# Mixture-of-experts feed-forward with shared experts and a gated stencil update

A Trainium2 kernel in raw Bass, and a series of changes to it. Each change is traced through the code, then its result is given.

The kernel runs 2 preliminary passes, 22 expert passes over routed units of 8, 4 or 2 sample slots, and 32 shared passes, each cut into 8 chunks of the hidden width. Tensor computes a first product per chunk into the `hbank` ring and, `LAG` trips later, a second product into the four `acc` banks, while scalar and vector split operands into high and low F32R parts. gpsimd streams raw expert weights into `RW`, and sync loads samples, stores expert outputs from `EO` to `eo_d`, and reads them back for the gates and the residual. Tensor, scalar and vector follow the same chunk order, and counting semaphores such as `w_hi`, `w_lo`, `t_prod`, `t_free`, `acc_done`, `acc_free` and `eo_out` order the engines. The buffers allocated after `early` closes, among them `QQ` and `OT`, share bytes with the expert weight buffers.

## The inputs

The reference program's inputs, by name, type and shape:

~~~text
x: float32 [128, 64, 256]
itok_B_0_2: int32 [128]
condB_zX: float32 [128]
condB_zY: float32 [128]
condB_zR: float32 [128]
L0_cond_wi: float32 [5, 256, 1024]
L0_cond_wo: float32 [5, 1024, 256]
L0_cond_swi: float32 [2, 256, 1024]
L0_cond_swo: float32 [2, 1024, 256]
L0_cond_g1: float32 [768, 256]
L0_cond_g2: float32 [256, 3]
~~~

## The kernel

This version passes the check below. Parts that the changes do not touch are left out, as marked.

~~~python
from contextlib import ExitStack
import concourse.bass as bass
from concourse import mybir
F32 = mybir.dt.float32
F32R = mybir.dt.float32r
I32 = mybir.dt.int32
ALU = mybir.AluOpType
ACT = mybir.ActivationFunctionType
AX_X = mybir.AxisListType.X
NS, S, D, F, E = 128, 64, 256, 1024, 5
NC = F // 128
NBIG, NSMALL, NTINY = 13, 5, 4
NU = NBIG + NSMALL + NTINY
NSLOT = 8 * NBIG + 4 * NSMALL + 2 * NTINY
UNIT_ORDER = "BBTBBSBTBSBBTBSBSBTBSB"
UNIT_SIZE = {"B": 8, "S": 4, "T": 2}
SLOT_BASE = {"B": 0, "S": 8 * NBIG, "T": 8 * NBIG + 4 * NSMALL}
UNITS = [(SLOT_BASE[_k] + UNIT_SIZE[_k] * UNIT_ORDER[:_i].count(_k), UNIT_SIZE[_k]) for _i, _k in enumerate(UNIT_ORDER)]
NT = NS // 8
HRING = 3
NH = 4
LAG = 2
ROWS_AT = 3
LAST_ORDER = (0, 3, 1, 2)
PRE, EXP, SH = "pre", "exp", "sh"
PASSES = ([(PRE, i) for i in range(2)] + [(EXP, u) for u in range(NU)] +
          [(SH, 2 * t + b) for t in range(NT) for b in range(2)])
FIRST = 2 + NU
NP = len(PASSES)
CHUNKS = [(n, c) for n in range(NP) for c in range(NC)]
G = len(CHUNKS)
def width(n):
    kind, i = PASSES[n]
    return 128 if kind == PRE else 512 if kind == SH else S * UNITS[i][1]
def blocks(n):
    return width(n) // 128
def tile_of(n):
    kind, i = PASSES[n]
    return 0 if kind == PRE else 1 + i if kind == EXP else 1 + NU + i // 2
def block_order(n):
    return LAST_ORDER if n == NP - 1 else range(blocks(n))
ACC = {}
for _n in range(NP):
    for _j in block_order(_n):
        ACC[_n, _j] = len(ACC) + 1
def acc_before(n, j):
    return max([ACC[m, j] for m in range(n) if (m, j) in ACC], default=0)
def tile_parts(n, c):
    if n == 0 or n >= FIRST - 1:
        return []
    tile = tile_of(n) + 1
    big = UNITS[tile - 1][1] == 8
    if c == (4 if n == 1 else 3):
        return [(tile, 0 if big else None)]
    return [(tile, 1)] if c == (5 if n == 1 else 6) and big else []
T_ORDER = ["counts"]
for _n, _c in CHUNKS:
    if (_n, _c) == (0, ROWS_AT):
        T_ORDER.append("rows")
    T_ORDER += tile_parts(_n, _c)
    if (_n, _c) == (2, 6):
        T_ORDER.append("gate s")
    if (_n, _c) == (FIRST, 6):
        T_ORDER.append("gate e")
    if (_n, _c) == (FIRST, 7):
        T_ORDER.append("hidden")
    if (_n, _c) == (FIRST + 1, 0):
        T_ORDER.append("logits")
    if (_n, _c) == (FIRST + 1, 1):
        T_ORDER.append("spread")
T_AT = {key: i + 1 for i, key in enumerate(T_ORDER)}
XT_ORDER = [key for key in T_ORDER if isinstance(key, tuple)]
XT_AT = {key: i + 1 for i, key in enumerate(XT_ORDER)}
def next_tile(n, c):
    if c != 4 or n < FIRST - 1 or n >= NP - 2:
        return None
    if n == FIRST - 1:
        return 0
    t, b = PASSES[n][1] // 2, PASSES[n][1] % 2
    return t + 1 if b == 1 else None
LAST_PASS = {tile_of(n): n for n in range(NP)}
def tile_last(tile):
    return (tile, 1) if (tile, 1) in T_AT else (tile, None)
FIRST_CUTS = {(0, 3): (0, 0), (0, 4): (0, 2), (0, 5): (0, 1), (0, 6): (0, 3), (0, 7): (1, 0), (1, 1): (1, 1), (1, 5): (2, 0),
              (1, 6): (2, 2), (2, 1): (2, 1), (2, 2): (2, 3), (2, 4): (1, 3), (2, 7): (1, 2)}
def cuts_at(n, c):
    out = [FIRST_CUTS[n, c]] if (n, c) in FIRST_CUTS else []
    at = {2: 0, 4: 2} if 2 <= n < 1 + NU and UNITS[n - 2][1] == 2 else {2: 0, 4: 2, 5: 1, 7: 3}
    if 2 <= n < 1 + NU and c in at:
        out.append((n + 1, at[c]))
    if 3 <= n <= 1 + NU and UNITS[n - 3][1] == 2 and c < 2:
        out.append((n, 1 + 2 * c))
    return out
def low_parts_at(n, c):
    if n < 2:
        return cuts_at(n, c)
    return cuts_at(n, c - 1) if c else cuts_at(n - 1, NC - 1) if n > 2 else []
CUT_ORDER = [k for n, c in CHUNKS for k in cuts_at(n, c)]
CUT_HI = {k: i + 1 for i, k in enumerate(CUT_ORDER)}
CUT_LO = CUT_HI
def slots_of(u):
    return UNITS[u]
class Tally:
    def __init__(self, sem):
        self.sem = sem
        self.n = 0
    def up(self, k=1):
        self.n += k
        return self.sem, k
def cond_resid_program(nc, x, itok, zx, zy, zr, wi, wo, swi, swo, g1, g2, out):
    eo_d = nc.dram_tensor("eo_scratch", (NS + NSLOT, S, D), F32, kind="Internal").ap()
    ctx = ExitStack()
    with ctx:
        def sb(name, shape, dt=F32, c=ctx):
            return c.enter_context(nc.sbuf_tensor(name, shape, dt))
        def sem(name):
            return ctx.enter_context(nc.semaphore(name))
        SWH = [sb(f"swh{i}", [128, 2, F], F32R) for i in range(2)]
        SWL = [sb(f"swl{i}", [128, 2, F], F32R) for i in range(2)]
        SWO = [sb(f"swo{i}", [128, NC, 2 * D], F32R) for i in range(2)]
        HH = sb("hh", [128, NH, 512], F32R)
        HL = sb("hl", [128, NH, 512], F32R)
        XH = [sb(f"xh{i}", [128, 1024], F32R) for i in range(2)]
        XL = [sb(f"xl{i}", [128, 1024], F32R) for i in range(2)]
        XF = sb("xf", [128, 2, 128])
        HF = sb("hf", [128, NH, 128])
        XS = [sb(f"xs{i}", [128, 4, D]) for i in range(2)]
        EO = [sb(f"eo{i}", [128, 4, D]) for i in range(2)]
        ident = sb("ident", [128, 128])
        ltri = sb("ltri", [128, 128])
        ones = sb("ones", [128, 128])
        rowi = sb("rowi", [128, NSLOT])
        b8 = sb("b8", [128, 128])
        outdef = sb("outdef", [1, NSLOT])
# ... lines 135 to 153 left out
        WB = sb("wb", [128, 6, NT])
        NZ = sb("nz", [128, NT])
        C2 = sb("c2", [128, NT])
        with ExitStack() as early:
            EWH = [sb(f"ewh{i}", [128, 2, F], F32R, early) for i in range(2)]
            EWL = [sb(f"ewl{i}", [128, 2, F], F32R, early) for i in range(2)]
            EWO = [sb(f"ewo{i}", [128, NC, 2 * D], F32R, early) for i in range(2)]
            RW = [sb(f"rw{i}", [128, 1024], F32, early) for i in range(4)]
        EI = [sb(f"ei{i}", [128, 4, D]) for i in range(2)]
        Y = [sb(f"y{i}", [128, 6, D]) for i in range(2)]
        SS = sb("ss", [128, 4, D])
        QQ = sb("qq", [128, 4, D])
        OT = [sb(f"ot{i}", [128, 4, D]) for i in range(2)]
# ... lines 167 to 172 left out
        hbank = [ctx.enter_context(nc.psum_tensor(f"hbank{i}", [128, 512], F32)) for i in range(HRING)]
        tbank = ctx.enter_context(nc.psum_tensor("tbank", [128, 512], F32))
        acc = [ctx.enter_context(nc.psum_tensor(f"acc{i}", [128, 512], F32)) for i in range(4)]
# ... lines 176 to 180 left out
        acc_hi = sem("acc_hi")
        acc_free = sem("acc_free")
        t_prod = sem("t_prod")
        t_hi = sem("t_hi")
# ... lines 185 to 188 left out
        u_in = [sem(f"u_in{p}") for p in range(4)]
        w_hi = sem("w_hi")
        w_lo = sem("w_lo")
        xb_in = [sem(f"xb_in{i}") for i in range(2)]
        xz_done = sem("xz_done")
        xt_hi = sem("xt_hi")
        xt_lo = sem("xt_lo")
        x_in = [sem(f"x_in{i}") for i in range(2)]
        eo_out = [sem(f"eo_out{i}") for i in range(2)]
        dve_seq = sem("dve_seq")
        quad = sem("quad")
        gate_exp = sem("gate_exp")
        consts = sem("consts")
        lapx = sem("lapx")
        itok_in = sem("itok_in")
        z_in = sem("z_in")
        g_in = sem("g_in")
        e0_in = sem("e0_in")
        ei_in = [sem(f"ei_in{i}") for i in range(2)]
        halo_in = [sem(f"halo_in{i}") for i in range(2)]
        o_out = [sem(f"o_out{i}") for i in range(2)]
        XB, XZ = RW[0:2], RW[2]
        def unit_cols(a):
            return a[:].rearrange("p (k n) -> p k n", k=2)
        def tile_cols(a, k):
            return a[:].rearrange("p (j k n) -> p j k n", j=4, k=2)[:, :, k, :]
        def col(a):
            return a.rearrange("(p a) -> p a", a=1)
        def weights(n):
            kind, i = PASSES[n]
            if kind == EXP:
                return EWH[i % 2], EWL[i % 2], EWO[i % 2]
            return SWH[i % 2], SWL[i % 2], SWO[i % 2]
        def weight_set(n):
            kind, i = PASSES[n]
            return 2 + i if kind == EXP else i % 2
        def raw(ws, p):
            flat = (QQ, OT[0], EO[1], EO[0])[p][:].rearrange("q j d -> q (j d)") if ws == 1 else RW[p][:]
            return flat.rearrange("q (k f) -> q k f", k=2) if p < 2 else flat.rearrange("q (c d) -> q c d", c=4)
        def cut_parts(ws, p):
            wh, wl, woc = weights(ws)
            if p < 2:
                return wh[:, :, p * 512:(p + 1) * 512], wl[:, :, p * 512:(p + 1) * 512]
            cs = slice((p - 2) * 4, (p - 1) * 4)
            return woc[:, cs, 0:D], woc[:, cs, D:2 * D]
        def cut_done(ws, p):
            return w_lo, CUT_LO[ws, p]
        def piece_src(a, b, p):
            return a[:, :, p * 512:(p + 1) * 512] if p < 2 else b[:, (p - 2) * 4:(p - 1) * 4, :]
        def h_free(g):
            n, c = CHUNKS[g]
            if c == NC - 1:
                return acc_done, ACC[n, list(block_order(n))[-1]]
            return h_used, g + 1 - n
        def inner(t):
            return Y[t % 2][:, 1:5, :]
        def out_rows(a, t):
            return a[8 * t:8 * t + 8, :, :].rearrange("b (p j) d -> (b p) (j d)", j=4)
        x_slot = [0, 0]
        X_VAL = {}
        for tile in range(1 + NU + NT):
            x_slot[tile % 2] += 16 * (slots_of(tile - 1)[1] if 1 <= tile <= NU else 1)
            X_VAL[tile] = x_slot[tile % 2]
        st_slot = [0, 0]
        ST_VAL = {}
        for u in range(NU):
            st_slot[u % 2] += 16 * slots_of(u)[1]
            ST_VAL[u] = st_slot[u % 2]
        AT = {}
        block = ctx.enter_context(nc.Block())
        @block.vector
        def _(e):
            V = Tally(dve_seq)
            def T(i):
                return tmp[:, i:i + 1]
            e.memset(cols[:, 1:2], 1.0).then_inc(*V.up())
            e.memset(firsts[:, :, 0:1], 0.0).then_inc(*V.up())
            e.wait_ge(consts, 1)
            e.tensor_scalar(pid[:, 1:2], pid[:, 0:1], 7, None, ALU.bitwise_and).then_inc(*V.up())
            e.tensor_scalar(pid[:, 2:3], pid[:, 0:1], 3, None, ALU.logical_shift_right).then_inc(*V.up())
# ... lines 269 to 280 left out
            e.wait_ge(dve_seq, V.n)
            e.wait_ge(consts, 3)
            e.tensor_scalar(oneh[:], rowi[:, 0:E], cols[:, 2:3], None, ALU.is_equal).then_inc(*V.up())
            AT["oneh"] = V.n
# ... lines 285 to 288 left out
            e.wait_ge(x0_prod, 1)
            e.tensor_copy(XF[:].rearrange("p k n -> p (k n)"), acc[1][:, 0:256]).then_inc(x0_done, 1)
            e.wait_ge(t_free, T_AT["counts"])
            for a in range(3):
# ... lines 293 to 301 left out
            def first_units():
# ... lines 303 to 313 left out
                e.tensor_scalar(T(4), T(3), 4.0, None, ALU.mult).then_inc(*V.up())
                e.tensor_scalar(alone, alone, -1.0, float(NSLOT // 2 - 1), ALU.mult, ALU.add).then_inc(*V.up())
                e.wait_ge(dve_seq, V.n)
                e.tensor_scalar(base, tbl[:, 12, :], T(4), None, ALU.add).then_inc(*V.up())
# ... lines 318 to 325 left out
            def own_pair():
                e.wait_ge(dve_seq, V.n)
                e.scalar_tensor_tensor(T(5), my_base, pair, my_alone, ALU.add, ALU.subtract).then_inc(*V.up())
                e.scalar_tensor_tensor(T(6), pair, my_big, my_shift, ALU.is_lt, ALU.mult).then_inc(*V.up())
                e.scalar_tensor_tensor(T(7), pair, -2.0, rank, ALU.mult, ALU.add).then_inc(*V.up())
                e.wait_ge(dve_seq, V.n)
                e.scalar_tensor_tensor(T(8), pair, my_small, T(5), ALU.is_lt, ALU.mult).then_inc(*V.up())
                e.wait_ge(dve_seq, V.n)
                e.scalar_tensor_tensor(T(9), T(8), T(6), my_alone, ALU.add, ALU.add).then_inc(*V.up())
            def own_slot():
                e.wait_ge(dve_seq, V.n)
                e.scalar_tensor_tensor(T(10), T(9), 2.0, T(7), ALU.mult, ALU.add).then_inc(*V.up())
                e.wait_ge(dve_seq, V.n)
                e.tensor_scalar(msel[:], rowi[:], T(10), None, ALU.is_equal).then_inc(*V.up())
                AT["msel"] = V.n
            def slot_table():
                e.wait_ge(t_prod, T_AT["rows"])
                e.tensor_copy(rowf[:].rearrange("p a n -> p (a n)"), tbank[0:1, 0:2 * NSLOT]).then_inc(*V.up())
                e.tensor_copy(tab[:, 2, :], tbank[0:1, 2 * NSLOT:3 * NSLOT]).then_inc(t_free, 1)
                e.wait_ge(dve_seq, V.n)
                e.tensor_copy(tab[:, 0, :], rowf[:, 0, :]).then_inc(*V.up())
                AT["samples"] = V.n
                e.wait_ge(consts, 7)
                e.scalar_tensor_tensor(rowf[:, 1, :], rowf[:, 1, :], 0.5, outdef[:],
                                       ALU.is_lt, ALU.mult).then_inc(*V.up())
                e.wait_ge(dve_seq, V.n)
                e.tensor_tensor(tab[:, 1, :], rowf[:, 0, :], rowf[:, 1, :], ALU.add).then_inc(*V.up())
                AT["targets"] = V.n
            def tile_low(tile, k):
                hi, lo = unit_cols(XH[tile % 2]), unit_cols(XL[tile % 2])
                e.wait_ge(t_hi, XT_AT[tile, k])
                if k is None:
                    w = S * UNITS[tile - 1][1]
                    e.tensor_tensor(lo[:, :, 0:w], tbank[:, 0:2 * w].rearrange("p (k n) -> p k n", k=2),
                                    hi[:, :, 0:w].bitcast(F32), ALU.subtract).then_inc(t_free, 1)
                else:
                    e.tensor_tensor(lo[:, k, :], tbank[:], hi[:, k, :].bitcast(F32),
                                    ALU.subtract).then_inc(t_free, 1)
            def turn_tile(t):
                if t == 0:
                    e.wait_ge(*cut_done(1 + NU, 2))
                else:
                    e.wait_ge(xt_lo, t)
                e.wait_ge(xb_in[t % 2], 256 * (t // 2 + 1))
                e.transpose(XZ[:], XB[t % 2][:]).then_inc(xz_done, 1)
            def tile_low_whole(t):
                tile = 1 + NU + t
                e.wait_ge(xt_hi, t + 1)
                e.tensor_tensor(XL[tile % 2][:], XZ[:], XH[tile % 2][:].bitcast(F32), ALU.subtract).then_inc(xt_lo, 1)
            def gate_masks():
                e.tensor_scalar(mask16[:], rowi[:, 0:NT], pidf[:, 2:3], None, ALU.is_equal).then_inc(*V.up())
                e.tensor_scalar(selb[:], b8[:], pidf[:, 1:2], None, ALU.is_equal).then_inc(*V.up())
                e.wait_ge(z_in, 48)
                e.wait_ge(dve_seq, V.n)
                for a in range(3, 6):
                    e.tensor_scalar(wx[:, a, :], mask16[:], vals[:, a:a + 1], None, ALU.mult).then_inc(*V.up())
# ... lines 382 to 423 left out
            def evacuate(n):
                kind, i = PASSES[n]
                if kind == PRE:
                    e.wait_ge(acc_done, ACC[n, 0])
                    e.tensor_copy(S01[:, i, :], acc[0][:, 0:D]).then_inc(acc_free, 1)
                    return
                for j in block_order(n):
                    e.wait_ge(acc_hi, ACC[n, j] - 2)
                    if kind == EXP:
                        dst = EO[i % 2][:, j, :]
                        e.tensor_tensor(dst, acc[j][:, D:2 * D], dst, ALU.add).then_inc(acc_free, 1)
                    else:
                        t, b = i // 2, i % 2
                        dst = EO[b][:, j, :]
                        e.scalar_tensor_tensor(dst, acc[j][:, D:2 * D], WB[:, 1 + b, t:t + 1], dst,
                                               ALU.mult, ALU.add).then_inc(acc_free, 1)
                    if n == NP - 1:
                        y = inner(NT - 1)[:, j, :]
                        e.wait_ge(acc_free, ACC[n, j])
                        e.wait_ge(dve_seq, V.n)
                        e.tensor_tensor(y, y, EO[1][:, j, :], ALU.add).then_inc(*V.up())
                        AT["last", j] = V.n
            def cut_low(ws, p):
                hi, lo = cut_parts(ws, p)
                e.wait_ge(w_hi, CUT_HI[ws, p])
                e.tensor_tensor(lo, raw(ws, p), hi.bitcast(F32), ALU.subtract).then_inc(w_lo, 1)
            def residual(t):
                tile = 1 + NU + t
                e.wait_ge(ei_in[t % 2], 16 * (t // 2 + 1))
                e.wait_ge(x_in[tile % 2], X_VAL[tile])
                e.wait_ge(dve_seq, V.n)
                e.scalar_tensor_tensor(inner(t), EI[t % 2][:], WB[:, 0, t:t + 1], XS[tile % 2][:],
                                       ALU.mult, ALU.add).then_inc(*V.up())
                AT["residual", t] = V.n
            def add_shared(t, b):
                n = FIRST + 2 * t + b
                e.wait_ge(acc_free, ACC[n, 3])
                e.wait_ge(dve_seq, V.n)
                e.tensor_tensor(inner(t), inner(t), EO[b][:], ALU.add).then_inc(*V.up())
                AT["shared", t, b] = V.n
            def lap_x(t):
                y = inner(t)
                e.wait_ge(dve_seq, V.n)
                e.tensor_tensor(SS[:, :, 1:D - 1], y[:, :, 0:D - 2], y[:, :, 2:D], ALU.add).then_inc(*V.up())
                e.tensor_scalar(SS[:, :, 0:D:D - 1], y[:, :, 1:D:D - 3], 2.0, None, ALU.mult).then_inc(*V.up())
            def react(t):
                e.wait_ge(quad, t + 1)
                e.wait_ge(dve_seq, V.n)
                e.tensor_tensor(QQ[:], QQ[:], inner(t), ALU.mult).then_inc(*V.up())
            def add_x(t):
                e.wait_ge(dve_seq, V.n)
                e.scalar_tensor_tensor(QQ[:], SS[:], WB[:, 3, t:t + 1], QQ[:], ALU.mult,
                                       ALU.add).then_inc(*V.up())
            def lap_y(t):
                y = Y[t % 2]
                e.wait_ge(halo_in[t % 2], 96 * (t // 2 + 1))
                e.wait_ge(dve_seq, V.n)
                e.tensor_tensor(SS[:], y[:, 0:4, :], y[:, 2:6, :], ALU.add).then_inc(*V.up())
            def result(t):
                if t >= 2:
                    e.wait_ge(o_out[t % 2], 16 * (t // 2))
                e.wait_ge(dve_seq, V.n)
                e.scalar_tensor_tensor(OT[t % 2][:], SS[:], WB[:, 4, t:t + 1], QQ[:], ALU.mult,
                                       ALU.add).then_inc(*V.up())
                AT["result", t] = V.n
            def last_tile(t):
                y = inner(t)
                e.wait_ge(quad, NT - 1 + 2)
                e.wait_ge(dve_seq, V.n)
                e.tensor_tensor(QQ[:, 0:4:3, :], QQ[:, 0:4:3, :], y[:, 0:4:3, :], ALU.mult).then_inc(*V.up())
                e.wait_ge(quad, NT - 1 + 4)
                e.tensor_tensor(QQ[:, 1:3, :], QQ[:, 1:3, :], y[:, 1:3, :], ALU.mult).then_inc(*V.up())
                e.wait_ge(lapx, 8)
                add_x(t)
                lap_y(t)
                e.wait_ge(o_out[t % 2], 16 * (t // 2))
                e.wait_ge(dve_seq, V.n)
                for a in range(2):
                    js = slice(2 * a, 2 * a + 2)
                    e.scalar_tensor_tensor(OT[t % 2][:, js, :], SS[:, js, :], WB[:, 4, t:t + 1], QQ[:, js, :],
                                           ALU.mult, ALU.add).then_inc(*V.up())
                    AT["result", t, a] = V.n
            for g in range(G + LAG):
                n, c = CHUNKS[g] if g < G else (NP, g - G)
                if (n, c) == (0, ROWS_AT):
                    slot_table()
                if g < G:
                    for tile, k in tile_parts(n, c):
                        tile_low(tile, k)
                    if next_tile(n, c) is not None:
                        turn_tile(next_tile(n, c))
                    if next_tile(n, c - 1) is not None:
                        tile_low_whole(next_tile(n, c - 1))
                if (n, c) == (2, 6):
                    e.wait_ge(t_prod, T_AT["gate s"])
                    e.tensor_copy(gT[:, 2:6, :].rearrange("p a n -> p (a n)"), tbank[:]).then_inc(t_free, 1)
                if (n, c) == (FIRST, 3):
                    gate_masks()
                if (n, c) == (FIRST, 6):
                    e.wait_ge(t_prod, T_AT["gate e"])
                    e.tensor_copy(gT[:, 0:2, :].rearrange("p a n -> p (a n)"), tbank[:, 0:256]).then_inc(t_free, 1)
                if (n, c) == (FIRST, 7):
                    e.wait_ge(t_prod, T_AT["hidden"])
# ... lines 527 to 542 left out
                if g < G:
                    for ws, p in low_parts_at(n, c):
                        cut_low(ws, p)
                if FIRST <= n < NP:
                    t, b = PASSES[n][1] // 2, PASSES[n][1] % 2
# ... lines 548 to 558 left out
                        if c == 4:
                            add_x(t - 1)
                        if c == 5:
                            lap_y(t - 1)
                        if c == 6:
                            result(t - 1)
            last_tile(NT - 1)
        @block.tensor
        def _(e):
            e.wait_ge(consts, 4)
            e.wait_ge(dve_seq, AT["oneh"])
            e.matmul(tbank[:, 0:E], ltri[:], oneh[:], start=True, stop=True)
            e.matmul(tbank[:, E:2 * E], ones[:], oneh[:], start=True, stop=True).then_inc(t_prod, 1)
            e.wait_ge(consts, 5)
            e.wait_ge(x_in[0], X_VAL[0])
            e.transpose(acc[1][:, 0:128], XS[0][:, 0, 0:128], ident[:])
            e.transpose(acc[1][:, 128:256], XS[0][:, 0, 128:256], ident[:]).then_inc(x0_prod, 1)
            def slot_rows():
                e.wait_ge(t_free, T_AT["rows"] - 1)
                e.wait_ge(dve_seq, AT["msel"])
                for a in range(2):
                    e.matmul(tbank[0:1, a * NSLOT:(a + 1) * NSLOT], cols[:, a:a + 1], msel[:], start=True, stop=True)
                e.matmul(tbank[0:1, 2 * NSLOT:3 * NSLOT], cols[:, 2:3], msel[:], start=True,
                         stop=True).then_inc(t_prod, 1)
            def transposes(tile, k):
                src = XS[tile % 2]
                e.wait_ge(t_free, T_AT[tile, k] - 1)
                e.wait_ge(x_in[tile % 2], X_VAL[tile])
                if k is None:
                    js = UNITS[tile - 1][1] // 2
                    for kk in range(2):
                        for j in range(js):
                            at = (kk * js + j) * 128
                            i = e.transpose(tbank[:, at:at + 128], src[:, j, kk * 128:(kk + 1) * 128], ident[:])
                    i.then_inc(t_prod, 1)
                    return
                for j in range(3):
                    e.transpose(tbank[:, j * 128:(j + 1) * 128], src[:, j, k * 128:(k + 1) * 128], ident[:])
                e.transpose(tbank[:, 384:512], src[:, 3, k * 128:(k + 1) * 128], ident[:]).then_inc(t_prod, 1)
            def gate_hidden():
                e.wait_ge(t_free, T_AT["hidden"] - 1)
                e.wait_ge(g_in, 32)
                for m in range(2):
                    for k in range(6):
                        i = e.matmul(tbank[:, m * 128:(m + 1) * 128], g1s[:, k, m * 128:(m + 1) * 128], gT[:, k, :],
                                     start=(k == 0), stop=(k == 5))
                i.then_inc(t_prod, 1)
            def first_product(g):
# ... lines 607 to 611 left out
                if PASSES[n][0] == PRE:
# ... lines 613 to 618 left out
                    e.matmul(bank[:, 0:128], rw[:, 0, cs], XF[:, 0, :], start=True, stop=False)
                    e.matmul(bank[:, 0:128], rw[:, 1, cs], XF[:, 1, :], start=False, stop=True).then_inc(h_prod, 1)
                    return
                wh, wl, _ = weights(n)
# ... lines 623 to 632 left out
                if c % 4 == 0:
                    e.wait_ge(*cut_done(weight_set(n), c // 4))
                cs = slice(c * 128, (c + 1) * 128)
                for k in range(2):
# ... lines 637 to 640 left out
            def second_product(g):
# ... lines 642 to 644 left out
                if PASSES[n][0] == PRE:
                    if c == 0 and n > 0:
                        e.wait_ge(acc_free, acc_before(n, 0))
                    if c % 4 == 0:
                        e.wait_ge(w_in[n][2 + c // 4], 16)
                    e.matmul(acc[0][:, 0:D], HF[:, g % NH, :], raw(n, 2 + c // 4)[:, c % 4, :],
                             start=(c == 0), stop=last).then_inc(acc_done if last else h_used, 1)
                    return
                woc = weights(n)[2]
                if c % 4 == 0:
                    e.wait_ge(*cut_done(weight_set(n), 2 + c // 4))
                order = list(block_order(n))
                for j in order:
                    js = slice(j * 128, (j + 1) * 128)
                    if c == 0 and acc_before(n, j):
                        e.wait_ge(acc_free, acc_before(n, j))
                    e.matmul(acc[j][:, 0:2 * D], HH[:, g % NH, js], woc[:, c, :], start=(c == 0), stop=False)
                    m = e.matmul(acc[j][:, D:2 * D], HL[:, g % NH, js], woc[:, c, 0:D], start=False, stop=last)
                    if last:
                        m.then_inc(acc_done, 1)
                    elif j == order[-1]:
                        m.then_inc(h_used, 1)
            for g in range(G + LAG):
                n, c = CHUNKS[g] if g < G else (NP, g - G)
                if (n, c) == (0, ROWS_AT):
                    slot_rows()
                if g < G:
                    for tile, k in tile_parts(n, c):
                        transposes(tile, k)
                if (n, c) == (2, 6):
                    e.wait_ge(t_free, T_AT["gate s"] - 1)
                    e.wait_ge(acc_free, ACC[1, 0])
                    for a in range(2):
                        for k in range(2):
                            i = e.transpose(tbank[:, (2 * a + k) * 128:(2 * a + k + 1) * 128],
                                            S01[:, a, k * 128:(k + 1) * 128], ident[:])
                    i.then_inc(t_prod, 1)
                if (n, c) == (FIRST, 6):
                    e.wait_ge(t_free, T_AT["gate e"] - 1)
# ... lines 684 to 688 left out
                if (n, c) == (FIRST + 1, 0):
                    e.wait_ge(t_free, T_AT["logits"] - 1)
                    e.matmul(tbank[:, 0:3], z1[:, 0, :], g2s[:, 0, :], start=True, stop=False)
                    e.matmul(tbank[:, 0:3], z1[:, 1, :], g2s[:, 1, :], start=False, stop=True).then_inc(t_prod, 1)
                if (n, c) == (FIRST + 1, 1):
                    e.wait_ge(t_free, T_AT["spread"] - 1)
                    e.wait_ge(dve_seq, AT["gates"])
                    e.matmul(tbank[:, 0:6 * NT], selb[:], wx[:].rearrange("p a t -> p (a t)"), start=True,
                             stop=True).then_inc(t_prod, 1)
                if g < G:
                    first_product(g)
# ... lines 700 to 702 left out
        def _(e):
# ... lines 704 to 716 left out
            def tile_high_whole(t):
                tile = 1 + NU + t
                e.wait_ge(xz_done, t + 1)
                e.wait_ge(h_prod, (LAST_PASS[tile - 2] + 1) * NC)
                e.activation(XH[tile % 2][:], XZ[:], ACT.Copy).then_inc(xt_hi, 1)
            def hidden_high(g):
                n, c = CHUNKS[g]
                w = width(n)
                e.wait_ge(h_prod, g + 1)
                if g >= 2 * NC + NH:
                    e.wait_ge(*h_free(g - NH))
                e.activation(HH[:, g % NH, 0:w], hbank[g % HRING][:, 0:w], ACT.Relu).then_inc(h_hi, 1)
            def evacuate(n):
                kind, i = PASSES[n]
                for j in block_order(n):
                    if kind == EXP:
                        if j == 0 and i < 2:
                            e.wait_ge(*cut_done(1, 3 - i))
                        if j == 0 and i >= 2:
                            e.wait_ge(eo_out[i % 2], ST_VAL[i - 2])
                        e.wait_ge(acc_done, ACC[n, j])
                        e.activation(EO[i % 2][:, j, :], acc[j][:, 0:D], ACT.Copy).then_inc(acc_hi, 1)
                        continue
                    t, b = i // 2, i % 2
                    if j == 0 and t == 0:
                        e.wait_ge(eo_out[b], ST_VAL[NU - 1 if (NU - 1) % 2 == b else NU - 2])
                        e.wait_ge(t_free, T_AT["spread"])
                    if j == 0 and t >= 1:
                        e.wait_ge(dve_seq, AT["shared", t - 1, b])
                    e.wait_ge(acc_done, ACC[n, j])
                    e.activation(EO[b][:, j, :], acc[j][:, 0:D], ACT.Copy,
                                 scale=WB[:, 1 + b, t:t + 1]).then_inc(acc_hi, 1)
            def cut_high(ws, p):
                if ws < 2:
                    e.wait_ge(w_in[ws][p], 16)
                else:
                    e.wait_ge(u_in[p], 16 * (ws - 1))
                    if ws >= 4:
                        e.wait_ge(acc_done, ACC[ws - 2, blocks(ws - 2) - 1])
                e.activation(cut_parts(ws, p)[0], raw(ws, p), ACT.Copy).then_inc(w_hi, 1)
            def first_samples():
                e.wait_ge(t_free, T_AT["rows"])
                e.wait_ge(dve_seq, AT["samples"])
                for b in range(1, 8, 2):
                    e.reg_load(regs[b // 2], tab[0:1, 0, b:b + 1])
                    v = e.snap(regs[b // 2], min_val=0, max_val=NS - 1)
                    e.dma_start(XS[1][b:128:8, :, :], x[bass.ds(v, 1), :, :].rearrange("a (p j) d -> (a p) j d", p=16)) \
                        .then_inc(x_in[1], 16)
            def quadratic(t):
                e.wait_ge(dve_seq, AT["shared", t, 1])
                if t == 0:
                    e.wait_ge(dve_seq, AT["wb"])
                if t >= 1:
                    e.wait_ge(dve_seq, AT["result", t - 1])
                e.activation(QQ[:], inner(t), ACT.Identity, scale=NZ[:, t:t + 1], bias=C2[:, t:t + 1]).then_inc(quad, 1)
            for g in range(G + LAG):
# ... lines 773 to 785 left out
                if g < G:
                    for ws, p in cuts_at(n, c):
                        cut_high(ws, p)
                if (n, c) == (0, NC - 1):
# ... lines 790 to 799 left out
        def _(e):
            reg = e.alloc_register("expert")
            e.iota(pid[:, 0:1], [[1, 1]], base=0, channel_multiplier=1).then_inc(consts, 1)
            e.memset(ones[:], 1.0).then_inc(consts, 1)
            e.iota(rowi[:], [[1, NSLOT]], base=0, channel_multiplier=0,
                   allow_small_or_imprecise_dtypes=True).then_inc(consts, 1)
            e.wait_ge(consts, 3)
            e.affine_select(out=ltri[:], in_=ones[:], compare_op=ALU.is_ge, fill=0.0, base=-1,
                            pattern=[[1, 128]], channel_multiplier=-1).then_inc(consts, 1)
            e.affine_select(out=ident[:], in_=ones[:], compare_op=ALU.is_equal, fill=0.0, base=0,
                            pattern=[[-1, 128]], channel_multiplier=1).then_inc(consts, 1)
            e.iota(b8[:], [[1, 8], [0, 16]], base=0, channel_multiplier=0,
                   allow_small_or_imprecise_dtypes=True).then_inc(consts, 1)
            e.iota(outdef[:], [[1, NSLOT]], base=NS, channel_multiplier=0,
                   allow_small_or_imprecise_dtypes=True).then_inc(consts, 1)
            def load_unit(u, pieces):
                ws = 2 + u
                e.reg_load(reg, tab[0:1, 2, slots_of(u)[0]:slots_of(u)[0] + 1])
                v = e.snap(reg, min_val=0, max_val=E - 1)
                a = wi[bass.ds(v, 1), :, :].rearrange("a (k p) f -> p (a k) f", p=128)
                b = wo[bass.ds(v, 1), :, :].rearrange("a (c p) d -> p (a c) d", p=128)
                for p in pieces:
                    e.wait_ge(*cut_done(0 if ws == 2 else ws - 1, p))
                    if ws == 2:
                        if p:
                            e.wait_ge(x_in[1], X_VAL[1])
                        g = 3 if p in (0, 2) else 7
                        if p < 2:
                            e.wait_ge(h_prod, g + 1)
                        else:
                            e.wait_ge(*h_free(g))
                    e.dma_start(raw(ws, p), piece_src(a, b, p)).then_inc(u_in[p], 16)
            e.wait_ge(t_free, T_AT["rows"])
            e.wait_ge(dve_seq, AT["samples"])
            load_unit(0, (0, 2, 1))
            load_unit(0, (3,))
            for u in range(1, NU):
                load_unit(u, (0, 2, 1, 3))
            t = NT - 1
            for j in LAST_ORDER:
                y = inner(t)[:, j, :]
                e.wait_ge(dve_seq, AT["last", j])
                e.wait_ge(dve_seq, AT["result", t - 1])
                e.tensor_tensor(SS[:, j, 1:D - 1], y[:, 0:D - 2], y[:, 2:D], ALU.add).then_inc(lapx, 1)
                e.tensor_tensor(SS[:, j, 0:D:D - 1], y[:, 1:D:D - 3], y[:, 1:D:D - 3], ALU.add).then_inc(lapx, 1)
        @block.sync
        def _(e):
            regs = [e.alloc_register(f"sample{k}") for k in range(4)]
            def table_value(row, slot, k, hi):
                e.reg_load(regs[k], tab[0:1, row, slot:slot + 1])
                return e.snap(regs[k], min_val=0, max_val=hi)
            def load_unit_x(u, part=None):
                tile = 1 + u
                s0, k = slots_of(u)
                if tile == 2:
                    e.wait_ge(x0_prod, 1)
                    e.wait_ge(x_in[1], X_VAL[1])
                if tile >= 3:
                    e.wait_ge(t_prod, T_AT[tile_last(tile - 2)])
                for b in part or range(k):
                    v = table_value(0, s0 + b, b % 4, NS - 1)
                    e.dma_start(XS[tile % 2][b:128:k, 0:k // 2, :],
                                x[bass.ds(v, 1), :, :].rearrange("a (p j) d -> (a p) j d", p=128 // k)) \
                        .then_inc(x_in[tile % 2], 16)
            def store_unit(u):
                s0, k = slots_of(u)
                n = 2 + u
                e.wait_ge(acc_free, ACC[n, blocks(n) - 1])
                for b in range(k):
                    v = table_value(1, s0 + b, b % 4, NS + NSLOT - 1)
                    e.dma_start(eo_d[bass.ds(v, 1), :, :].rearrange("a (p j) d -> (a p) j d", p=128 // k),
                                EO[u % 2][b:128:k, 0:k // 2, :]).then_inc(eo_out[u % 2], 16)
            def load_tile_x(t):
                tile = 1 + NU + t
                if t < 2:
                    e.wait_ge(t_prod, T_AT[tile_last(tile - 2)])
                else:
                    e.wait_ge(dve_seq, AT["residual", t - 2])
                e.dma_start(XS[tile % 2][:].rearrange("p j d -> p (j d)"), out_rows(x, t)).then_inc(x_in[tile % 2], 16)
            def load_tile_blocks(t):
                if t == 0:
                    e.wait_ge(*cut_done(1 + NU, 0))
                if t == 1:
                    e.wait_ge(*cut_done(1 + NU, 1))
                if t >= 2:
                    e.wait_ge(xz_done, t - 1)
                to = XB[t % 2][:].rearrange("p (j n) -> p j n", n=128)
                for q in range(4):
                    rows = x[8 * t + 2 * q:8 * t + 2 * q + 2, :, :].rearrange("b (m j) (k d) -> (b m) (j k) d", j=4, k=2)
                    for a in range(4):
                        e.dma_start(to[32 * a:32 * a + 32, :, 32 * q:32 * q + 32],
                                    rows[:, :, 32 * a:32 * a + 32]).then_inc(xb_in[t % 2], 16)
            def load_tile_eo(t):
                if t >= 2:
                    e.wait_ge(dve_seq, AT["residual", t - 2])
                e.dma_start(EI[t % 2][:].rearrange("p j d -> p (j d)"), out_rows(eo_d, t)).then_inc(ei_in[t % 2], 16)
            def shifted(t):
                y = Y[t % 2]
                for a, b in ((0, 112), (112, 127)):
                    e.dma_start(y[a + 1:b + 1, 0, :], y[a:b, 4, :]).then_inc(halo_in[t % 2], 16)
                    e.dma_start(y[a:b, 5, :], y[a + 1:b + 1, 1, :]).then_inc(halo_in[t % 2], 16)
            def halos(t):
                e.wait_ge(dve_seq, AT["shared", t, 1])
                shifted(t)
            def reflected(t):
                y = Y[t % 2]
                e.wait_ge(halo_in[t % 2], 96 * (t // 2) + 64)
                e.dma_start(y[0:128:16, 0, :], y[0:128:16, 2, :]).then_inc(halo_in[t % 2], 16)
                e.dma_start(y[15:128:16, 5, :], y[15:128:16, 3, :]).then_inc(halo_in[t % 2], 16)
# ... lines 909 to 921 left out
            e.wait_ge(dve_seq, AT["targets"])
            for u in range(NU):
                if u + 2 < NU:
                    load_unit_x(u + 2)
                elif u + 2 == NU:
                    load_tile_x(0)
                if u == NU - 1:
                    load_tile_blocks(0)
                if u >= 1:
                    store_unit(u - 1)
            store_unit(NU - 1)
            e.wait_ge(eo_out[0], ST_VAL[NU - 1 if NU % 2 else NU - 2])
            e.wait_ge(eo_out[1], ST_VAL[NU - 2 if NU % 2 else NU - 1])
            e.dma_start(E0[:], eo_d[0:NS, 0, :]).then_inc(e0_in, 16)
            e.dma_start(g1s[:], g1.rearrange("(k p) d -> p k d", p=128)).then_inc(g_in, 16)
            load_tile_eo(0)
            load_tile_x(1)
            load_tile_blocks(1)
            load_tile_eo(1)
            for t in range(1, NT):
                halos(t - 1)
                reflected(t - 1)
                if t + 1 < NT:
# ... lines 945 to 962 left out
_INS = ["x", "itok_B_0_2", "condB_zX", "condB_zY", "condB_zR", "L0_cond_wi", "L0_cond_wo", "L0_cond_swi",
        "L0_cond_swo", "L0_cond_g1", "L0_cond_g2"]
def kernel(**inputs):
# ... lines 966 to 970 left out
    for name in _INS:
        a = np.ascontiguousarray(inputs[name])
        arrays[f"in_{name}"] = a
        args.append(nc.dram_tensor(f"in_{name}", a.shape, mybir.dt.from_np(a.dtype), kind="ExternalInput").ap())
    args.append(nc.dram_tensor("out_0", (NS, S, D), F32, kind="ExternalOutput").ap())
# ... lines 976 to 979 left out
~~~

## The check

Each version is built for the chip and then run in the instruction-level simulator with its race detector on. The run must end, and the outputs must be finite and agree with the reference within bounds. A version can fail by a data race (a PSUM bank conflict among them), a semaphore race, a deadlock, NaN or inf, wrong values, a read of memory that it has not written, or a refusal by the build. The simulator fills memory that was never written with NaN and refuses most reads of bytes that still belong to an earlier tile.

## Change 1, to the kernel above

~~~diff
--- before.py
+++ after.py
@@ -20,7 +20,8 @@
 HRING = 3
 NH = 4
 LAG = 2
-ROWS_AT = 3
+ROWS_AT = 4
+WARM = 14
 LAST_ORDER = (0, 3, 1, 2)
 PRE, EXP, SH = "pre", "exp", "sh"
 PASSES = ([(PRE, i) for i in range(2)] + [(EXP, u) for u in range(NU)] +
@@ -58,7 +59,7 @@
     if (_n, _c) == (0, ROWS_AT):
         T_ORDER.append("rows")
     T_ORDER += tile_parts(_n, _c)
-    if (_n, _c) == (2, 6):
+    if (_n, _c) == (2, 2):
         T_ORDER.append("gate s")
     if (_n, _c) == (FIRST, 6):
         T_ORDER.append("gate e")
@@ -81,10 +82,10 @@
 LAST_PASS = {tile_of(n): n for n in range(NP)}
 def tile_last(tile):
     return (tile, 1) if (tile, 1) in T_AT else (tile, None)
-FIRST_CUTS = {(0, 3): (0, 0), (0, 4): (0, 2), (0, 5): (0, 1), (0, 6): (0, 3), (0, 7): (1, 0), (1, 1): (1, 1), (1, 5): (2, 0),
-              (1, 6): (2, 2), (2, 1): (2, 1), (2, 2): (2, 3), (2, 4): (1, 3), (2, 7): (1, 2)}
+FIRST_CUTS = {(0, 4): [(0, 0)], (0, 5): [(0, 2)], (0, 6): [(0, 1)], (0, 7): [(0, 3)], (1, 3): [(2, 0)], (1, 6): [(2, 2)],
+              (2, 0): [(1, 0)], (2, 1): [(1, 1), (2, 1)], (2, 2): [(2, 3)], (2, 4): [(1, 3)], (2, 7): [(1, 2)]}
 def cuts_at(n, c):
-    out = [FIRST_CUTS[n, c]] if (n, c) in FIRST_CUTS else []
+    out = list(FIRST_CUTS.get((n, c), ()))
     at = {2: 0, 4: 2} if 2 <= n < 1 + NU and UNITS[n - 2][1] == 2 else {2: 0, 4: 2, 5: 1, 7: 3}
     if 2 <= n < 1 + NU and c in at:
         out.append((n + 1, at[c]))
@@ -514,7 +515,7 @@
                         turn_tile(next_tile(n, c))
                     if next_tile(n, c - 1) is not None:
                         tile_low_whole(next_tile(n, c - 1))
-                if (n, c) == (2, 6):
+                if (n, c) == (2, 2):
                     e.wait_ge(t_prod, T_AT["gate s"])
                     e.tensor_copy(gT[:, 2:6, :].rearrange("p a n -> p (a n)"), tbank[:]).then_inc(t_free, 1)
                 if (n, c) == (FIRST, 3):
@@ -565,6 +566,9 @@
             last_tile(NT - 1)
         @block.tensor
         def _(e):
+            e.wait_ge(consts, 2)
+            for _ in range(WARM):
+                e.matmul(acc[3][:, 0:128], ones[:], ones[:], start=True, stop=True)
             e.wait_ge(consts, 4)
             e.wait_ge(dve_seq, AT["oneh"])
             e.matmul(tbank[:, 0:E], ltri[:], oneh[:], start=True, stop=True)
@@ -671,7 +675,7 @@
                 if g < G:
                     for tile, k in tile_parts(n, c):
                         transposes(tile, k)
-                if (n, c) == (2, 6):
+                if (n, c) == (2, 2):
                     e.wait_ge(t_free, T_AT["gate s"] - 1)
                     e.wait_ge(acc_free, ACC[1, 0])
                     for a in range(2):
@@ -835,6 +839,14 @@
             load_unit(0, (3,))
             for u in range(1, NU):
                 load_unit(u, (0, 2, 1, 3))
+            u = NU - 1
+            s0, k = slots_of(u)
+            e.wait_ge(acc_free, ACC[2 + u, blocks(2 + u) - 1])
+            for b in range(1, k, 2):
+                e.reg_load(reg, tab[0:1, 1, s0 + b:s0 + b + 1])
+                v = e.snap(reg, min_val=0, max_val=NS + NSLOT - 1)
+                e.dma_start(eo_d[bass.ds(v, 1), :, :].rearrange("a (p j) d -> (a p) j d", p=128 // k),
+                            EO[u % 2][b:128:k, 0:k // 2, :]).then_inc(eo_out[u % 2], 16)
             t = NT - 1
             for j in LAST_ORDER:
                 y = inner(t)[:, j, :]
@@ -861,11 +873,11 @@
                     e.dma_start(XS[tile % 2][b:128:k, 0:k // 2, :],
                                 x[bass.ds(v, 1), :, :].rearrange("a (p j) d -> (a p) j d", p=128 // k)) \
                         .then_inc(x_in[tile % 2], 16)
-            def store_unit(u):
+            def store_unit(u, part=None):
                 s0, k = slots_of(u)
                 n = 2 + u
                 e.wait_ge(acc_free, ACC[n, blocks(n) - 1])
-                for b in range(k):
+                for b in part or range(k):
                     v = table_value(1, s0 + b, b % 4, NS + NSLOT - 1)
                     e.dma_start(eo_d[bass.ds(v, 1), :, :].rearrange("a (p j) d -> (a p) j d", p=128 // k),
                                 EO[u % 2][b:128:k, 0:k // 2, :]).then_inc(eo_out[u % 2], 16)
@@ -929,7 +941,7 @@
                     load_tile_blocks(0)
                 if u >= 1:
                     store_unit(u - 1)
-            store_unit(NU - 1)
+            store_unit(NU - 1, range(0, slots_of(NU - 1)[1], 2))
             e.wait_ge(eo_out[0], ST_VAL[NU - 1 if NU % 2 else NU - 2])
             e.wait_ge(eo_out[1], ST_VAL[NU - 2 if NU % 2 else NU - 1])
             e.dma_start(E0[:], eo_d[0:NS, 0, :]).then_inc(e0_in, 16)
~~~

The change delays "rows" and the first cuts, moves "gate s" earlier, adds warm-up matmuls, and has gpsimd store the last unit's odd slots. Two things are to be checked: whether cut_low(3, 0) writes EWL[1] only after every read of the raw pieces in QQ and OT[0] sharing its bytes, and whether eo_out[1] may be incremented from both the sync and gpsimd queues.

Once `early` closes, `EI`, `Y` and `SS` take 24 KiB per partition, the bytes of `EWH[0]`, `EWH[1]` and `EWL[0]`, so `QQ` and `OT[0]` lie on `EWL[1]`. cut_low(3, 0) writes the first 2 KiB of each. Vector reads `QQ` in cut_low(1, 0) at (2, 1) and `OT[0]` in cut_low(1, 1) at (2, 2), the eighth `w_lo`; cut_low(3, 0) follows at (2, 3).

Its own wait is `w_hi` at 11, scalar's count, behind a load that needed `w_lo` at 5. The tile wait at (2, 3) leads back to `t_free` at 5, the "gate s" copy, issued after cut_low(1, 0) but before cut_low(1, 1). Nothing that this write waits on asks `w_lo` for 8, so the read of `OT[0]` and the write of `EWL[1]` race. The Trainium skill (VectorE: DVE Perf Modes) finds one intervening operation enough even for a read-after-write, and more stand between here, so the chip would likely keep this order, but the simulator's rule asks for a semaphore.

On `eo_out[1]` sync adds 1120 and gpsimd 64, and both final waits ask for all 1184. Those stores follow pass 23, long after the race.

Verdict: it fails with a data race.

Result: the version failed with a data race.

~~~text
RaceCondition: Single-core race (core 0)
WRITE(ewl1) without proper synchronization with prior op READ(ot0) which is DVE instruction #79, but this WRITE is only synchronized with DVE instructions through #77.
Prior Instruction I-208 : DVE TensorTensor wait:S[w_hi]>=8 out=[dt.float32r@swl1_set+512:[[2048, 128], [1024, 2], [1, 512]]] in=[dt.float32@ot0_set:[[1024, 128], [1, 1024]], dt.float32@swh1_set+512:[[2048, 128], [1024, 2], [1, 512]]] op=AluOpType.subtract  update:S[w_lo]++1
Current Instruction I-218 : DVE TensorTensor wait:S[w_hi]>=11 out=[dt.float32r@ewl1_set:[[2048, 128], [1024, 2], [1, 512]]] in=[dt.float32@rw0_set:[[1024, 128], [1, 1024]], dt.float32@ewh1_set:[[2048, 128], [1024, 2], [1, 512]]] op=AluOpType.subtract  update:S[w_lo]++1
~~~

## Change 2, to the kernel above

~~~diff
--- before.py
+++ after.py
@@ -20,7 +20,8 @@
 HRING = 3
 NH = 4
 LAG = 2
-ROWS_AT = 3
+ROWS_AT = 4
+WARM = 14
 LAST_ORDER = (0, 3, 1, 2)
 PRE, EXP, SH = "pre", "exp", "sh"
 PASSES = ([(PRE, i) for i in range(2)] + [(EXP, u) for u in range(NU)] +
@@ -58,7 +59,7 @@
     if (_n, _c) == (0, ROWS_AT):
         T_ORDER.append("rows")
     T_ORDER += tile_parts(_n, _c)
-    if (_n, _c) == (2, 6):
+    if (_n, _c) == (2, 1):
         T_ORDER.append("gate s")
     if (_n, _c) == (FIRST, 6):
         T_ORDER.append("gate e")
@@ -81,10 +82,10 @@
 LAST_PASS = {tile_of(n): n for n in range(NP)}
 def tile_last(tile):
     return (tile, 1) if (tile, 1) in T_AT else (tile, None)
-FIRST_CUTS = {(0, 3): (0, 0), (0, 4): (0, 2), (0, 5): (0, 1), (0, 6): (0, 3), (0, 7): (1, 0), (1, 1): (1, 1), (1, 5): (2, 0),
-              (1, 6): (2, 2), (2, 1): (2, 1), (2, 2): (2, 3), (2, 4): (1, 3), (2, 7): (1, 2)}
+FIRST_CUTS = {(0, 4): [(0, 0)], (0, 5): [(0, 2)], (0, 6): [(0, 1)], (0, 7): [(0, 3)], (1, 3): [(2, 0)], (1, 6): [(2, 2)],
+              (2, 0): [(1, 0)], (2, 1): [(1, 1), (2, 1)], (2, 2): [(2, 3)], (2, 4): [(1, 3)], (2, 7): [(1, 2)]}
 def cuts_at(n, c):
-    out = [FIRST_CUTS[n, c]] if (n, c) in FIRST_CUTS else []
+    out = list(FIRST_CUTS.get((n, c), ()))
     at = {2: 0, 4: 2} if 2 <= n < 1 + NU and UNITS[n - 2][1] == 2 else {2: 0, 4: 2, 5: 1, 7: 3}
     if 2 <= n < 1 + NU and c in at:
         out.append((n + 1, at[c]))
@@ -514,7 +515,7 @@
                         turn_tile(next_tile(n, c))
                     if next_tile(n, c - 1) is not None:
                         tile_low_whole(next_tile(n, c - 1))
-                if (n, c) == (2, 6):
+                if (n, c) == (2, 1):
                     e.wait_ge(t_prod, T_AT["gate s"])
                     e.tensor_copy(gT[:, 2:6, :].rearrange("p a n -> p (a n)"), tbank[:]).then_inc(t_free, 1)
                 if (n, c) == (FIRST, 3):
@@ -565,6 +566,9 @@
             last_tile(NT - 1)
         @block.tensor
         def _(e):
+            e.wait_ge(consts, 2)
+            for _ in range(WARM):
+                e.matmul(acc[3][:, 0:128], ones[:], ones[:], start=True, stop=True)
             e.wait_ge(consts, 4)
             e.wait_ge(dve_seq, AT["oneh"])
             e.matmul(tbank[:, 0:E], ltri[:], oneh[:], start=True, stop=True)
@@ -671,7 +675,7 @@
                 if g < G:
                     for tile, k in tile_parts(n, c):
                         transposes(tile, k)
-                if (n, c) == (2, 6):
+                if (n, c) == (2, 1):
                     e.wait_ge(t_free, T_AT["gate s"] - 1)
                     e.wait_ge(acc_free, ACC[1, 0])
                     for a in range(2):
@@ -835,6 +839,14 @@
             load_unit(0, (3,))
             for u in range(1, NU):
                 load_unit(u, (0, 2, 1, 3))
+            u = NU - 1
+            s0, k = slots_of(u)
+            e.wait_ge(acc_free, ACC[2 + u, blocks(2 + u) - 1])
+            for b in range(1, k, 2):
+                e.reg_load(reg, tab[0:1, 1, s0 + b:s0 + b + 1])
+                v = e.snap(reg, min_val=0, max_val=NS + NSLOT - 1)
+                e.dma_start(eo_d[bass.ds(v, 1), :, :].rearrange("a (p j) d -> (a p) j d", p=128 // k),
+                            EO[u % 2][b:128:k, 0:k // 2, :]).then_inc(eo_out[u % 2], 16)
             t = NT - 1
             for j in LAST_ORDER:
                 y = inner(t)[:, j, :]
@@ -861,11 +873,11 @@
                     e.dma_start(XS[tile % 2][b:128:k, 0:k // 2, :],
                                 x[bass.ds(v, 1), :, :].rearrange("a (p j) d -> (a p) j d", p=128 // k)) \
                         .then_inc(x_in[tile % 2], 16)
-            def store_unit(u):
+            def store_unit(u, part=None):
                 s0, k = slots_of(u)
                 n = 2 + u
                 e.wait_ge(acc_free, ACC[n, blocks(n) - 1])
-                for b in range(k):
+                for b in part or range(k):
                     v = table_value(1, s0 + b, b % 4, NS + NSLOT - 1)
                     e.dma_start(eo_d[bass.ds(v, 1), :, :].rearrange("a (p j) d -> (a p) j d", p=128 // k),
                                 EO[u % 2][b:128:k, 0:k // 2, :]).then_inc(eo_out[u % 2], 16)
@@ -929,7 +941,7 @@
                     load_tile_blocks(0)
                 if u >= 1:
                     store_unit(u - 1)
-            store_unit(NU - 1)
+            store_unit(NU - 1, range(0, slots_of(NU - 1)[1], 2))
             e.wait_ge(eo_out[0], ST_VAL[NU - 1 if NU % 2 else NU - 2])
             e.wait_ge(eo_out[1], ST_VAL[NU - 2 if NU % 2 else NU - 1])
             e.dma_start(E0[:], eo_d[0:NS, 0, :]).then_inc(e0_in, 16)
~~~

The change delays "rows" and the first cuts, moves "gate s" to (2, 1), adds warm-up matmuls, and splits the last unit's store between sync and gpsimd. Two things are to be checked: whether eo_out[1] stays well ordered with increments from two queues, and whether tensor issues pass 1's last second_product before it waits for acc_free to reach ACC[1, 0].

Unit 21 has eight slots in `EO[1]`. The earlier odd units put 66 × 16 = 1056 on `eo_out[1]`; sync's even slots add 64 and gpsimd's odd slots 64. Sync and scalar wait for `ST_VAL[21]`, 1184, the whole sum, so neither passes with a store outstanding.

`ACC[1, 0]` is 2, and trip (2, 1) is g = 17. There tensor meets `e.wait_ge(acc_free, ACC[1, 0])` ahead of `first_product(g)`. The loop covers `range(G + LAG)` with first products only for g < G, so second products trail by `LAG` = 2. The one for g = 15, chunk (1, 7), belongs to the tail of trip 17, behind that wait. It alone raises `acc_done` to 2, which evacuate(1) on vector needs before `acc_free` becomes 2. Tensor waits for a product further down its own queue, and vector parks on `t_prod` at 5 for the "gate s" transposes: deadlock.

A second fault, cut_low(3, 0) overwriting `OT[0]` unordered with cut_low(1, 1), stands at (2, 3), which vector never reaches.

Verdict: it deadlocks.

Result: the version deadlocked.

~~~text
DeadlockException: Deadlock detected!
simulate(): machine quiescent with 60 timeline(s) still parked — deadlock:
  core 0 I-12542: parked on SemWait { wait: SyncWait { sync_type: semaphore, id: 107, ant_name: Some("t_prod"), wait_mode: sem_ge_imm, wait_value: Some(7), wait_reg: None }, receive_overhead_ns: 0 }
  core 0 I-15046: parked on SemWait { wait: SyncWait { sync_type: semaphore, id: 125, ant_name: Some("w_lo"), wait_mode: sem_ge_imm, wait_value: Some(9), wait_reg: None }, receive_overhead_ns: 8 }
  core 0 I-198: parked on SemWait { wait: SyncWait { sync_type: semaphore, id: 107, ant_name: Some("t_prod"), wait_mode: sem_ge_imm, wait_value: Some(5), wait_reg: None }, receive_overhead_ns: 7 }
[cut]
~~~

## Change 3, to the kernel above

~~~diff
--- before.py
+++ after.py
@@ -20,7 +20,8 @@
 HRING = 3
 NH = 4
 LAG = 2
-ROWS_AT = 3
+ROWS_AT = 4
+WARM = 14
 LAST_ORDER = (0, 3, 1, 2)
 PRE, EXP, SH = "pre", "exp", "sh"
 PASSES = ([(PRE, i) for i in range(2)] + [(EXP, u) for u in range(NU)] +
@@ -58,7 +59,7 @@
     if (_n, _c) == (0, ROWS_AT):
         T_ORDER.append("rows")
     T_ORDER += tile_parts(_n, _c)
-    if (_n, _c) == (2, 6):
+    if (_n, _c) == (2, 2):
         T_ORDER.append("gate s")
     if (_n, _c) == (FIRST, 6):
         T_ORDER.append("gate e")
@@ -81,10 +82,10 @@
 LAST_PASS = {tile_of(n): n for n in range(NP)}
 def tile_last(tile):
     return (tile, 1) if (tile, 1) in T_AT else (tile, None)
-FIRST_CUTS = {(0, 3): (0, 0), (0, 4): (0, 2), (0, 5): (0, 1), (0, 6): (0, 3), (0, 7): (1, 0), (1, 1): (1, 1), (1, 5): (2, 0),
-              (1, 6): (2, 2), (2, 1): (2, 1), (2, 2): (2, 3), (2, 4): (1, 3), (2, 7): (1, 2)}
+FIRST_CUTS = {(0, 4): [(0, 0)], (0, 5): [(0, 2)], (0, 6): [(0, 1)], (0, 7): [(0, 3)], (1, 3): [(2, 0)], (1, 6): [(2, 2)],
+              (2, 0): [(1, 0)], (2, 1): [(1, 1), (2, 1)], (2, 2): [(2, 3)], (2, 4): [(1, 3)], (2, 7): [(1, 2)]}
 def cuts_at(n, c):
-    out = [FIRST_CUTS[n, c]] if (n, c) in FIRST_CUTS else []
+    out = list(FIRST_CUTS.get((n, c), ()))
     at = {2: 0, 4: 2} if 2 <= n < 1 + NU and UNITS[n - 2][1] == 2 else {2: 0, 4: 2, 5: 1, 7: 3}
     if 2 <= n < 1 + NU and c in at:
         out.append((n + 1, at[c]))
@@ -195,6 +196,7 @@
         xt_lo = sem("xt_lo")
         x_in = [sem(f"x_in{i}") for i in range(2)]
         eo_out = [sem(f"eo_out{i}") for i in range(2)]
+        last_out = sem("last_out")
         dve_seq = sem("dve_seq")
         quad = sem("quad")
         gate_exp = sem("gate_exp")
@@ -252,7 +254,7 @@
         st_slot = [0, 0]
         ST_VAL = {}
         for u in range(NU):
-            st_slot[u % 2] += 16 * slots_of(u)[1]
+            st_slot[u % 2] += 16 * slots_of(u)[1] // (2 if u == NU - 1 else 1)
             ST_VAL[u] = st_slot[u % 2]
         AT = {}
         block = ctx.enter_context(nc.Block())
@@ -445,6 +447,8 @@
                         AT["last", j] = V.n
             def cut_low(ws, p):
                 hi, lo = cut_parts(ws, p)
+                if (ws, p) == (3, 0):
+                    e.wait_ge(*cut_done(1, 1))
                 e.wait_ge(w_hi, CUT_HI[ws, p])
                 e.tensor_tensor(lo, raw(ws, p), hi.bitcast(F32), ALU.subtract).then_inc(w_lo, 1)
             def residual(t):
@@ -514,7 +518,7 @@
                         turn_tile(next_tile(n, c))
                     if next_tile(n, c - 1) is not None:
                         tile_low_whole(next_tile(n, c - 1))
-                if (n, c) == (2, 6):
+                if (n, c) == (2, 2):
                     e.wait_ge(t_prod, T_AT["gate s"])
                     e.tensor_copy(gT[:, 2:6, :].rearrange("p a n -> p (a n)"), tbank[:]).then_inc(t_free, 1)
                 if (n, c) == (FIRST, 3):
@@ -565,6 +569,9 @@
             last_tile(NT - 1)
         @block.tensor
         def _(e):
+            e.wait_ge(consts, 2)
+            for _ in range(WARM):
+                e.matmul(acc[3][:, 0:128], ones[:], ones[:], start=True, stop=True)
             e.wait_ge(consts, 4)
             e.wait_ge(dve_seq, AT["oneh"])
             e.matmul(tbank[:, 0:E], ltri[:], oneh[:], start=True, stop=True)
@@ -671,7 +678,7 @@
                 if g < G:
                     for tile, k in tile_parts(n, c):
                         transposes(tile, k)
-                if (n, c) == (2, 6):
+                if (n, c) == (2, 2):
                     e.wait_ge(t_free, T_AT["gate s"] - 1)
                     e.wait_ge(acc_free, ACC[1, 0])
                     for a in range(2):
@@ -740,6 +747,7 @@
                     t, b = i // 2, i % 2
                     if j == 0 and t == 0:
                         e.wait_ge(eo_out[b], ST_VAL[NU - 1 if (NU - 1) % 2 == b else NU - 2])
+                        e.wait_ge(last_out, 8 * slots_of(NU - 1)[1])
                         e.wait_ge(t_free, T_AT["spread"])
                     if j == 0 and t >= 1:
                         e.wait_ge(dve_seq, AT["shared", t - 1, b])
@@ -835,6 +843,14 @@
             load_unit(0, (3,))
             for u in range(1, NU):
                 load_unit(u, (0, 2, 1, 3))
+            u = NU - 1
+            s0, k = slots_of(u)
+            e.wait_ge(acc_free, ACC[2 + u, blocks(2 + u) - 1])
+            for b in range(1, k, 2):
+                e.reg_load(reg, tab[0:1, 1, s0 + b:s0 + b + 1])
+                v = e.snap(reg, min_val=0, max_val=NS + NSLOT - 1)
+                e.dma_start(eo_d[bass.ds(v, 1), :, :].rearrange("a (p j) d -> (a p) j d", p=128 // k),
+                            EO[u % 2][b:128:k, 0:k // 2, :]).then_inc(last_out, 16)
             t = NT - 1
             for j in LAST_ORDER:
                 y = inner(t)[:, j, :]
@@ -861,11 +877,11 @@
                     e.dma_start(XS[tile % 2][b:128:k, 0:k // 2, :],
                                 x[bass.ds(v, 1), :, :].rearrange("a (p j) d -> (a p) j d", p=128 // k)) \
                         .then_inc(x_in[tile % 2], 16)
-            def store_unit(u):
+            def store_unit(u, part=None):
                 s0, k = slots_of(u)
                 n = 2 + u
                 e.wait_ge(acc_free, ACC[n, blocks(n) - 1])
-                for b in range(k):
+                for b in part or range(k):
                     v = table_value(1, s0 + b, b % 4, NS + NSLOT - 1)
                     e.dma_start(eo_d[bass.ds(v, 1), :, :].rearrange("a (p j) d -> (a p) j d", p=128 // k),
                                 EO[u % 2][b:128:k, 0:k // 2, :]).then_inc(eo_out[u % 2], 16)
@@ -929,9 +945,10 @@
                     load_tile_blocks(0)
                 if u >= 1:
                     store_unit(u - 1)
-            store_unit(NU - 1)
+            store_unit(NU - 1, range(0, slots_of(NU - 1)[1], 2))
             e.wait_ge(eo_out[0], ST_VAL[NU - 1 if NU % 2 else NU - 2])
             e.wait_ge(eo_out[1], ST_VAL[NU - 2 if NU % 2 else NU - 1])
+            e.wait_ge(last_out, 8 * slots_of(NU - 1)[1])
             e.dma_start(E0[:], eo_d[0:NS, 0, :]).then_inc(e0_in, 16)
             e.dma_start(g1s[:], g1.rearrange("(k p) d -> p k d", p=128)).then_inc(g_in, 16)
             load_tile_eo(0)
~~~

The change reschedules "rows", the first cuts and "gate s", adds warm-up matmuls, and gives the last unit's odd-slot stores to gpsimd under a new semaphore, last_out. Two things are to be checked: whether cut_low(3, 0) writes EWL[1] only after the raw pieces in QQ and OT[0] are consumed, and whether eo_out and last_out together cover every store before EO or eo_d is reused.

cut_low(3, 0) writes `EWL[1]` columns 0 to 511 of both halves, bytes of `QQ` and `OT[0]`. Scalar reads those in cut_high(1, 0) and cut_high(1, 1), the seventh and eighth `w_hi`; the write waits for the eleventh. Vector's reads are the seventh and eighth `w_lo`, and `e.wait_ge(*cut_done(1, 1))` asks for 8. Tensor's pass 1 first products precede the "gate s" transposes, whose `t_prod` vector awaits at (2, 2), one trip earlier. The Trainium skill (PSUM — Partial Sum Buffer) states that the VectorE and ScalarE queues are strict FIFO and that matmuls complete in program order, so these counts cover every read.

Unit 21 has eight slots. Sync stores 0, 2, 4 and 6, so `eo_out[1]` ends at 66 × 16 + 64 = 1120, which is `ST_VAL[21]` with its last term halved. gpsimd stores 1, 3, 5 and 7, so `last_out` ends at 64, which is `8 * slots_of(NU - 1)[1]`. Scalar waits for `eo_out[b]` and `last_out` before each first shared write of `EO[b]`. Sync waits for 928, 1120 and 64 before reading `eo_d` into `E0` and `EI`. Every store has landed before reuse.

Verdict: it passes the check.

Result: the version passed the check.

## Change 4, on top of change 3

~~~diff
--- before.py
+++ after.py
@@ -948,7 +948,6 @@
             store_unit(NU - 1, range(0, slots_of(NU - 1)[1], 2))
             e.wait_ge(eo_out[0], ST_VAL[NU - 1 if NU % 2 else NU - 2])
             e.wait_ge(eo_out[1], ST_VAL[NU - 2 if NU % 2 else NU - 1])
-            e.wait_ge(last_out, 8 * slots_of(NU - 1)[1])
             e.dma_start(E0[:], eo_d[0:NS, 0, :]).then_inc(e0_in, 16)
             e.dma_start(g1s[:], g1.rearrange("(k p) d -> p k d", p=128)).then_inc(g_in, 16)
             load_tile_eo(0)
~~~

The change removes sync's wait on last_out before the load of E0, leaving scalar's wait in evacuate as the only one. Two things are to be checked: whether gpsimd's stores of the last unit's odd slots are ordered before sync's reads of eo_d into E0 and EI, and whether EO[1] stays unmodified until those stores have read it.

gpsimd stores slots 1, 3, 5 and 7 of unit 21 from `EO[1]` into `eo_d`, each raising `last_out` by 16. Sync stores slots 0, 2, 4 and 6, which bring `eo_out[1]` to 1056 + 64 = 1120. Before `e.dma_start(E0[:], eo_d[0:NS, 0, :])` sync now waits for `eo_out[0]` at 928 and `eo_out[1]` at 1120. Both count only sync's own stores.

gpsimd's target index ranges over `eo_d`, including the `NS` rows that `E0` reads. The Trainium skill (DMA: Bandwidth & Descriptors) says that only a completion semaphore orders a DMA that reads what another wrote, and these two come from different queues. Sync can issue the load once its four stores have landed while gpsimd's are in flight. The read of `eo_d` into `E0` races with those writes, and the chip could return stale rows too. The loads of `EI` for t = 0 and 1 follow without a further wait on `last_out`.

`EO[1]` itself is safe: at t == 0 scalar waits for `eo_out[b]` and for `last_out` at 64 before it writes `EO[b]`. That wait holds scalar, not sync.

Verdict: it fails with a data race.

Result: the version failed with a data race.

~~~text
RaceCondition: Single-core race (core 0)
READ(eo_scratch) without proper synchronization with prior op WRITE(eo_scratch) that updates last_out to 16, but this READ only waited on last_out >= 0. Both are SDMA packets (numbered per (queue, engine) ring, over the whole run, in the order their producers registered them): prior is packets on SWDGE queue 0 (qPoolDynamic) engines 0,1,2,3,4,5,6,7,8,9,10,11,12,13,14,15 (#88 on engine 0); current is packets on HWDGE queue of SP (qSPDynamicHW) engines 0,1,2,3,4,5,6,7,8,9,10,11,12,13,14,15 (#286 on engine 0): different DMA queues, and nothing but a waited semaphore orders packets across queues.  [cut]
[cut]
~~~
